# Expert-FFN phase: block tables built inside both path branches, two PSUM banks for the row transposes, earlier row-address loads, and simpler waits for unused blocks

A Trainium2 kernel in raw Bass, reviewed for correctness before it was run.

## The reference

~~~python
import numpy as np
import jax
import jax.numpy as jnp
def _softmax(x, axis=-1):
    return jax.nn.softmax(x, axis=axis)
def _gelu(x):
    return jax.nn.gelu(x, approximate=True)
def _silu(x):
    return jax.nn.silu(x)
def _sigmoid(x):
    return jax.nn.sigmoid(x)
def _layernorm(x, axis=-1, eps=1e-05):
    m = jnp.mean(x, axis=axis, keepdims=True)
    v = jnp.var(x, axis=axis, keepdims=True)
    return (x - m) / jnp.sqrt(v + eps)
def _scatter_add(tgt, idx, src, axis=0):
    return tgt.at[idx].add(src)
def _segment_sum(src, seg, n):
    return jax.ops.segment_sum(src, seg, n)
kernel_name = 'mk_gnn_ffn_d1_gnn_r8_f9ee32'
def setup_inputs(seed: int=0):
    np.random.seed(seed)
    _w = jnp.asarray
    def _rec_inputs():
        import jax
        import jax.numpy as jnp
        _gk = jax.random.key(seed)
        x = -0.0003713 + 1 * jax.random.normal(jax.random.fold_in(_gk, 1), (6250, 256), jnp.float32)
        src = jax.random.randint(jax.random.fold_in(_gk, 2), (200000,), 0, 6250, jnp.int32)
        dst = jnp.minimum((6250 * jax.random.uniform(jax.random.fold_in(_gk, 3), (200000,)) ** 2.0).astype(jnp.int32), 49999)
        _o = jnp.argsort(dst, stable=True)
        src = src[_o]
        dst = dst[_o]
        edge_type_16 = jax.random.randint(jax.random.fold_in(_gk, 12), (200000,), 0, 16, jnp.int32)
        return (x, src, dst, edge_type_16)
    x, src, dst, edge_type_16 = _rec_inputs()
    def _L0_gnn_setup():
        import jax, jax.numpy as jnp
        import numpy as np
        N_NODES = 6250
        N_EDGES = 100000
        HDIM = 256
        NUMRELS = 16
        def _gru_cell(x, h, w_ih, w_hh, b_ih, b_hh):
            gi = x @ w_ih.T + b_ih
            gh = h @ w_hh.T + b_hh
            i_r, i_z, i_n = jnp.split(gi, 3, axis=-1)
            h_r, h_z, h_n = jnp.split(gh, 3, axis=-1)
            r = jax.nn.sigmoid(i_r + h_r)
            z = jax.nn.sigmoid(i_z + h_z)
            n = jnp.tanh(i_n + r * h_n)
            return (1.0 - z) * n + z * h
        key = jax.random.key(seed)
        ks = jax.random.split(key, 9)
        h = jax.random.normal(ks[0], (N_NODES, HDIM), dtype=jnp.float32)
        relvectors = jax.random.normal(ks[1], (NUMRELS, HDIM), dtype=jnp.float32)
        s = 1.0 / np.sqrt(HDIM)
        w_ih = jax.random.uniform(ks[2], (3 * HDIM, HDIM), minval=-s, maxval=s, dtype=jnp.float32)
        w_hh = jax.random.uniform(ks[3], (3 * HDIM, HDIM), minval=-s, maxval=s, dtype=jnp.float32)
        b_ih = jax.random.uniform(ks[4], (3 * HDIM,), minval=-s, maxval=s, dtype=jnp.float32)
        b_hh = jax.random.uniform(ks[5], (3 * HDIM,), minval=-s, maxval=s, dtype=jnp.float32)
        edge_src = jax.random.randint(ks[6], (N_EDGES,), 0, N_NODES, dtype=jnp.int32)
        edge_dst = jax.random.randint(ks[7], (N_EDGES,), 0, N_NODES, dtype=jnp.int32)
        edge_rel = jax.random.randint(ks[8], (N_EDGES,), 0, NUMRELS, dtype=jnp.int32)
        return {'h': h, 'relvectors': relvectors, 'w_ih': w_ih, 'w_hh': w_hh, 'b_ih': b_ih, 'b_hh': b_hh, 'edge_src': edge_src, 'edge_dst': edge_dst, 'edge_rel': edge_rel}
    _L0_gnn_all = _L0_gnn_setup()
    _L0_gnn_in = {k: v for k, v in _L0_gnn_all.items() if k in ('relvectors', 'w_ih', 'w_hh', 'b_ih', 'b_hh')}
    del _L0_gnn_all
    def _L0_ffn_setup():
        import jax, jax.numpy as jnp
        import numpy as np
        B, S, D, E, H, K = (4, 512, 256, 8, 512, 2)
        key = jax.random.key(seed)
        ks = jax.random.split(key, 6)
        x = jax.random.normal(ks[0], (B, S, D), jnp.float32)
        Wg = jax.random.normal(ks[1], (D, E), jnp.float32) * 0.02
        bg = jnp.zeros((E,), jnp.float32)
        W1 = jax.random.normal(ks[2], (E, D, H), jnp.float32) * 0.02
        b1 = jnp.zeros((E, H), jnp.float32)
        W2 = jax.random.normal(ks[3], (E, H, D), jnp.float32) * 0.02
        b2 = jnp.zeros((E, D), jnp.float32)
        return {'x': x, 'Wg': Wg, 'bg': bg, 'W1': W1, 'b1': b1, 'W2': W2, 'b2': b2}
    _L0_ffn_all = _L0_ffn_setup()
    _L0_ffn_in = {k: v for k, v in _L0_ffn_all.items() if k in ('Wg', 'bg', 'W1', 'b1', 'W2', 'b2')}
    del _L0_ffn_all
    return {'x': x, 'src': src, 'dst': dst, 'edge_type_16': edge_type_16, 'L0_gnn_relvectors': _L0_gnn_in['relvectors'], 'L0_gnn_w_ih': _L0_gnn_in['w_ih'], 'L0_gnn_w_hh': _L0_gnn_in['w_hh'], 'L0_gnn_b_ih': _L0_gnn_in['b_ih'], 'L0_gnn_b_hh': _L0_gnn_in['b_hh'], 'L0_ffn_Wg': _L0_ffn_in['Wg'], 'L0_ffn_bg': _L0_ffn_in['bg'], 'L0_ffn_W1': _L0_ffn_in['W1'], 'L0_ffn_b1': _L0_ffn_in['b1'], 'L0_ffn_W2': _L0_ffn_in['W2'], 'L0_ffn_b2': _L0_ffn_in['b2']}
def reference(x, src, dst, edge_type_16, L0_gnn_relvectors, L0_gnn_w_ih, L0_gnn_w_hh, L0_gnn_b_ih, L0_gnn_b_hh, L0_ffn_Wg, L0_ffn_bg, L0_ffn_W1, L0_ffn_b1, L0_ffn_W2, L0_ffn_b2):
    import jax
    import jax.numpy as jnp
    def _L0_gnn_ref(h, relvectors, w_ih, w_hh, b_ih, b_hh, edge_src, edge_dst, edge_rel):
        import jax, jax.numpy as jnp
        import numpy as np
        N_NODES = 6250
        N_EDGES = 100000
        HDIM = 256
        NUMRELS = 16
        def _gru_cell(x, h, w_ih, w_hh, b_ih, b_hh):
            gi = x @ w_ih.T + b_ih
            gh = h @ w_hh.T + b_hh
            i_r, i_z, i_n = jnp.split(gi, 3, axis=-1)
            h_r, h_z, h_n = jnp.split(gh, 3, axis=-1)
            r = jax.nn.sigmoid(i_r + h_r)
            z = jax.nn.sigmoid(i_z + h_z)
            n = jnp.tanh(i_n + r * h_n)
            return (1.0 - z) * n + z * h
        msg = h[edge_src] + relvectors[edge_rel]
        red = jax.ops.segment_sum(msg, edge_dst, num_segments=h.shape[0])
        return _gru_cell(red, h, w_ih, w_hh, b_ih, b_hh)
    def _L0_ffn_ref(x, Wg, bg, W1, b1, W2, b2):
        import jax, jax.numpy as jnp
        import numpy as np
        B, S, D, E, H, K = (4, 512, 256, 8, 512, 2)
        Bv, Sv, Dv = x.shape
        gate_scores = x @ Wg + bg
        _, idx = jax.lax.top_k(gate_scores, K)
        mask = jax.nn.one_hot(idx, E, dtype=x.dtype).sum(axis=-2)
        xf = x.reshape(-1, Dv)
        mf = mask.reshape(-1, E)
        h = jax.nn.gelu(jnp.einsum('td,edh->teh', xf, W1) + b1[None], approximate=False)
        y = jnp.einsum('teh,ehd->ted', h, W2) + b2[None]
        out = jnp.einsum('ted,te->td', y, mf)
        return out.reshape(Bv, Sv, Dv)
    x = x + _L0_gnn_ref(_layernorm(x, axis=-1), L0_gnn_relvectors, L0_gnn_w_ih, L0_gnn_w_hh, L0_gnn_b_ih, L0_gnn_b_hh, src, dst, edge_type_16)
    x = x + _L0_ffn_ref(_layernorm(x, axis=-1)[None], L0_ffn_Wg, L0_ffn_bg, L0_ffn_W1, L0_ffn_b1, L0_ffn_W2, L0_ffn_b2)[0]
    return x
_drawn_inputs = setup_inputs
def setup_inputs(seed=0):
    import zlib
    import numpy as np
    out = dict(_drawn_inputs(seed))
    spreads = {'L0_ffn_bg': (0.0, 0.1), 'L0_ffn_b1': (0.0, 0.374), 'L0_ffn_b2': (0.0, 0.1)}
    factors = {'L0_gnn_b_ih': 6.475, 'L0_gnn_b_hh': 7.141}
    for name, (base, spread) in spreads.items():
        noise = np.random.default_rng([zlib.crc32(name.encode()), seed]).standard_normal(out[name].shape)
        drawn = base * np.exp(spread * noise) if base else spread * noise
        out[name] = jnp.asarray(drawn.astype(out[name].dtype))
    for name, factor in factors.items():
        out[name] = (out[name] * factor).astype(out[name].dtype)
    return out
~~~

## The kernel before

This version passed the check below.

Parts that the change does not touch are left out, as marked.

~~~python
from contextlib import ExitStack
from math import ceil, floor, sqrt
import numpy as np
import concourse.bass as bass
from concourse import mybir
F32 = mybir.dt.float32
BF16 = mybir.dt.bfloat16
F16 = mybir.dt.float16
F32R = mybir.dt.float32r
I32 = mybir.dt.int32
I16 = mybir.dt.int16
U8 = mybir.dt.uint8
U32 = mybir.dt.uint32
ALU = mybir.AluOpType
ACT = mybir.ActivationFunctionType
AX = mybir.AxisListType.X
ds = bass.ds
N, D, E, R = 6250, 256, 200000, 16
NE, H = 8, 512
KT = D // 128
HS = H // 128
EPS = 1e-5
UP = 2048.0
DOWN = 1.0 / UP
BIG = 1.0e6
CH = 128
GC = 4
GE = GC * CH
GROUPS = 392
RT = -(-GROUPS // 128)
WIN = 48
STEP_G = 2
SC = STEP_G * GC
PARTS = 3
PD = 2 * D
HEAD = 230
NS = (GROUPS - HEAD) // STEP_G
RING_S = 2
RING_G = RING_S * STEP_G
IDXR = 8
LEAD = 4
STEPS = GROUPS // STEP_G
HI = 49
HIS = HI + 1
ZONES = [(0, 42, 2, 3, 42), (42, 58, 2, 4, 32), (58, 82, 2, 5, 24), (82, 102, 2, 6, 20), (102, 120, 2, 7, 18),
         (120, 136, 2, 8, 16), (136, 148, 1, 5, 24), (148, 190, 1, 6, 21), (190, 226, 1, 7, 18), (226, HEAD, 1, 8, 16)]
WIDTHS = sorted({z[3] for z in ZONES})
AWX = WIDTHS[-1]
FULL = SC * R + 128 - R
GMAX = max(z[4] for z in ZONES)
IOTA = HI * AWX
MERGE = 256
ROWS_IN = 3
SUB = 125
T = 2 * SUB
TILES = N // T
LN_ROWS = 48
LN_J = 8
LN_CH = LN_ROWS // LN_J
LN_REST = N - 128 * LN_ROWS
XB = 4
HALVES = 2 * NS
FREE_FROM = HALVES - 12
SPACE = 6
CLOSE = 3
PIECES = 3
SLACK = 2000
BOUNDARY = int(N * (GE * HEAD / E) ** 2) // T
LIVE = 3 * T
LAPS = (N - 1) // LIVE
BANDS = 5
BT = TILES // BANDS
TB = 256
RS = 6528
BLOCKS = (2 * N + NE * (TB - 1)) // TB
XR = 6
WCH = 1024
WJOBS = 16
# ... lines 79 to 91 left out
GROUPED = edge_groups()
BATCHED = edge_batches()
BATCHES = len(BATCHED)
BATCH_OF = [b for b, (_, size, _) in enumerate(BATCHED) for _ in range(size)]
LAST_OF = [first + size - 1 for first, size, _ in BATCHED]
# ... lines 97 to 106 left out
BANKS = count_banks()
BANK_OF = [n for n, groups in enumerate(BANKS) for _ in groups]
# ... lines 109 to 112 left out
HEADC = max(T * (BOUNDARY + 1), max(merge_start(b) for b in range(BATCHES)) + MERGE)
RING0 = HEADC
ACOLS = HEADC + LIVE + WIN
# ... lines 116 to 159 left out
HALF_OF, PIECE_AT, ADDED_AT, ORDER, BEGIN = plan()
READ = [h + 2 for h in BEGIN]
ENDS = max(BEGIN[-1] + 14, HALVES + 4)
# ... lines 163 to 176 left out
RUNS, BW = band_runs()
# ... lines 178 to 184 left out
FREE_TILE = TILES - 1
# ... lines 186 to 226 left out
NCOL = 7 * RT + LAPS + 2 + BATCHES
NROWC = 128
def shape_constants():
    ident = np.eye(128, dtype=np.float32)
    ramp = np.tile(np.concatenate([np.arange(WIN), np.arange(R), np.zeros(128 * len(WIDTHS))]).astype(np.float32), (128, 1))
    for n, aw in enumerate(WIDTHS):
        ramp[:, WIN + R + 128 * n:WIN + R + 128 * (n + 1)] = np.arange(128)[None, :] // aw == np.arange(128)[:, None]
    twice = np.tile(np.repeat(np.arange(IOTA), 2).astype(np.float16), (128, 1))
# ... lines 235 to 243 left out
    cols += [np.tile(np.float32(LIVE) * np.arange(1, LAPS + 1, dtype=np.float32), (128, 1))]
# ... lines 245 to 253 left out
    cols = np.concatenate([cols, np.tile(rows, (128, 1)), pad.reshape(128, -1).view(np.float32)], axis=1)
    return ident, ramp, np.ascontiguousarray(cols), np.concatenate([twice, tri], axis=1)
def gnn_ffn_kernel(nc, x, src, dst, etype, rel, w_ih, w_hh, b_ih, b_hh, Wg, bg, W1, b1, W2, b2,
                   c_ident, c_ramp, c_cols, c_half, out):
    h_dram = nc.dram_tensor("h_table", [N, PD], F16).ap()
    w_dram = nc.dram_tensor("w_parts", [NE, 128, 4 * WCH], F16).ap()
    base_dram = nc.dram_tensor("base_table", [RT * 128 * GC], I32).ap()
    xs_dram = nc.dram_tensor("expert_rows", [NE * RS + TB, D + 1], F32).ap()
    with ExitStack() as ctx:
        def sb(name, shape, dt=F32):
            return ctx.enter_context(nc.sbuf_tensor(name, shape, dt))
        def sem(name):
            return ctx.enter_context(nc.semaphore(name))
# ... lines 267 to 320 left out
        with ExitStack() as third:
            def late(name, shape, dt=F32):
                return third.enter_context(nc.sbuf_tensor(name, shape, dt))
# ... lines 324 to 328 left out
            gh = late("gh", [128, 2, HS, TB], F16)
            gl = late("gl", [128, 2, HS, TB], F16)
            xh = late("xh", [128, 2, KT, TB], F16)
            xl = late("xl", [128, 2, KT, TB], F16)
            yo = late("yo", [128, 2, 2, D])
            b2bc = late("b2bc", [128, NE, D])
            b1cur = late("b1cur", [128, 2, HS])
            le = late("le", [1, BLOCKS, NE])
            len_ = late("len", [1, BLOCKS, NE])
            brow = late("brow", [1, 8, BLOCKS])
            firsts = late("firsts", [1, 2 * BLOCKS], I32)
            brow_i = late("brow_i", [1, 2 * BLOCKS], I32)
            tab = late("tab", [1, 2 * BLOCKS], I32)
            nb = late("nb", [1, 8 * NE])
            nb_i = late("nb_i", [1, 2 * NE], I32)
        with ExitStack() as first:
            def early(name, shape, dt=F32):
                return first.enter_context(nc.sbuf_tensor(name, shape, dt))
            early("h_place", [128, HI * PD], F16)
# ... lines 348 to 368 left out
        with ExitStack() as gates:
            zT = gates.enter_context(nc.sbuf_tensor("zT", [128, KT, T], F32))
# ... lines 371 to 390 left out
        with ExitStack() as keys:
            slo_i = keys.enter_context(nc.sbuf_tensor("slo_i", [128, HEAD * GC], I16))
# ... lines 393 to 398 left out
        with ExitStack() as early:
            to_slots = early.enter_context(nc.sbuf_tensor("to_slots", [GMAX, len(WIDTHS), 128], F32))
# ... lines 401 to 411 left out
        P = [ctx.enter_context(nc.psum_tensor(f"P{b}", [128, 512], F32)) for b in range(8)]
# ... lines 413 to 487 left out
        def _(sp):
# ... lines 489 to 522 left out
            for j in range(2):
                sp.dma_start(bgb[:, j * NE:(j + 1) * NE], bg.rearrange("(a e) -> a e", a=1).to_broadcast([128, NE])).then_inc(s_weights, 16)
            for to, a in ((tri, c_half[:, 2 * IOTA:2 * IOTA + 256]), (rowc, c_cols[:, NCOL:NCOL + NROWC])):
                sp.dma_start(to[:, :], a).then_inc(s_weights, 16)
# ... lines 527 to 538 left out
            for first, end, k, aw, size, c in zone_batches():
                zone = base_dram[GC * first:GC * end].rearrange("(c g k) -> g c k", g=size, k=k)
                sp.dma_start(group_i[0:size, c].unsqueeze(2), zone[:, :, 0:1], allow_slow_non_contiguous=True).then_inc(s_groups, 16)
            tail = base_dram.rearrange("(n k) -> n k", k=GC)[HEAD:GROUPS, 0:1]
            sp.dma_start(base_i[0:1, :], tail.rearrange("n k -> k n"), allow_slow_non_contiguous=True).then_inc(s_groups, 16)
# ... lines 544 to 546 left out
            for e in range(NE):
                sp.dma_start(xs_dram[e * RS:e * RS + TB, :].rearrange("(j p) q -> p j q", p=128), pads).then_inc(s_init, 16)
            def node_rows(t, i):
                return t[T * ORDER[i]:T * ORDER[i] + T, :].rearrange("(j p) d -> p j d", p=SUB)
# ... lines 551 to 581 left out
                    half = (job // NE) * 2 * WCH
                    sp.dma_start(w_dram[job % NE][:, half:half + 2 * WCH],
                                 parts[:, :, :].rearrange("p a n -> p (a n)")).then_inc(w_stored, 16)
                    if job + 1 < WJOBS:
                        load_raw(job + 1)
                if i + 1 < TILES:
                    sp.wait_ge(x2n_ready, i + 1)
                    sp.wait_ge(x_stored, 16 * (i + 1))
                    sp.dma_start(x1[:, :, :], node_rows(x, i + 1)).then_inc(x_loaded, 16)
            sp.wait_ge(tab_ready, 1)
            for n in range(2):
                sp.wait_ge(scattered[n], 64 * ((TILES + 1 - n) // 2))
            sp.wait_ge(s_init, 16 * (NE + 1))
            sp.wait_ge(x_stored, 16 * TILES)
            for b in range(BLOCKS):
                if b >= XR:
                    sp.wait_ge(y_added[b % 2], 32 * ((b - XR) // 2 + 1))
                at = sp.value_load(tab[0:1, b:b + 1], min_val=0, max_val=NE * RS)
                sp.dma_start(xrows[:, b % XR, :, :], xs_dram[ds(at, TB), :].rearrange("(j p) q -> p j q", p=128)).then_inc(x_in[b % XR], 16)
                if b == 1:
                    sp.dma_start(b2bc[:, :, :].rearrange("p e d -> p (e d)"),
                                 b2.rearrange("e d -> (e d)").rearrange("(a n) -> a n", a=1).to_broadcast([128, NE * D])).then_inc(late_loaded, 16)
            for n in range(2):
                sp.wait_ge(y_added[n], 32 * ((BLOCKS + 1 - n) // 2))
        @block.gpsimd
        def _(pool):
            nc.gpsimd.memset(acc[:, :, :], 0.0).then_inc(s_zero, 1)
# ... lines 609 to 623 left out
            def scatter(i):
                pool.wait_ge(slots_ready, i + 1)
                for c in range(2):
                    for j in range(2):
# ... lines 628 to 654 left out
            pool.wait_ge(firsts_ready, 1)
            def earlier(b):
                return [pool.value_load(firsts[0:1, n * BLOCKS + b:n * BLOCKS + b + 1], min_val=32, max_val=16 * BLOCKS)
                        for n in range(min(b, 2))]
            before = earlier(0)
            for b in range(BLOCKS):
                pool.wait_ge(y_out, b + 1)
                for n in range(min(b, 2)):
                    pool.wait_ge(y_added[n], before[n])
                for j in range(2):
                    nc.gpsimd.indirect_dma_start(
# ... lines 666 to 671 left out
        def _(act):
            def out_table(q):
# ... lines 674 to 676 left out
                o = (src_t, typ_t)[n][:, r * 128 * GC:(r * 128 + g) * GC].rearrange("p (g j) -> p g j", j=GC)
                nc.scalar.activation(o, P[2 + q % 4][:, :].rearrange("p (j g) -> p g j", j=GC)[:, 0:g, :], ACT.Copy).then_inc(s_tr_out, 1)
            def out_weights(q):
                act.wait_ge(s_tr, 3 * RT + q + 1)
                w, m = (wih_h, whh_h)[q // 3], q % 3
                nc.scalar.activation(w[:, :, m * 256:(m + 1) * 256],
                                     P[(6, 7, 2, 3, 4, 5)[q]][:, :].rearrange("p (k m) -> p k m", k=KT), ACT.Copy).then_inc(s_tr_out, 1)
            def roots(c):
                np_, nj = chunk_rows(c)
# ... lines 686 to 688 left out
            for c in range(LN_CH + 1):
# ... lines 690 to 698 left out
                if c == LN_CH:
                    act.wait_ge(s_head, 1)
                nc.scalar.activation(hs[0:np_, c * LN_J:c * LN_J + nj, 0:D], xc[0:np_, c % XB, 0:nj, :], ACT.Copy).then_inc(s_part1, 1)
                if c in (2, 3):
                    for r in range(RT):
# ... lines 704 to 706 left out
            def move_counts(n):
                act.wait_ge(counts_done, n + 1)
                nc.scalar.activation(cts[:, :], P[0][:, 256:256 + STEP_G * WIN], ACT.Copy).then_inc(cts_ready, 1)
            def move_group(g):
                groups = BANKS[BANK_OF[g]]
# ... lines 712 to 720 left out
                if n == 1:
                    nc.scalar.activation(amat[:, b % 2, :, s * aw:(s + 1) * aw],
                                         bank[:, 0:HIS * aw].rearrange("p (h w) -> p h w", w=aw), ACT.Copy).then_inc(a_moved, 1)
                else:
                    nc.scalar.activation(amat[:, b % 2, :, s * aw:(s + n) * aw].rearrange("p h (g w) -> p h g w", w=aw),
                                         bank[:, 0:n * HIS * aw].rearrange("p (g h w) -> p h g w", g=n, w=aw), ACT.Copy).then_inc(a_moved, n)
            def high_sums(b):
                act.wait_ge(a_cons, b + 1)
                if b:
                    act.wait_ge(a_merged, b)
                used = BATCHED[b][1] * BATCHED[b][2]
                nc.scalar.activation(s_h[0:used, :], P[1 + 3 * (b % 2)][0:used, 0:D], ACT.Copy).then_inc(a_high, 1)
            def copy_hT(i):
                act.wait_ge(h_trans, i + 1)
                if i:
                    act.wait_ge(gru_ready, i)
                nc.scalar.activation(h_h[:, :, :].rearrange("p k t -> p (k t)"), P[6][:, 0:KT * T], ACT.Copy, scale=DOWN).then_inc(hT_ready, 1)
            def bias_hn(i):
                act.wait_ge(hn_done, i + 1)
# ... lines 740 to 762 left out
            def high_x2(i):
                act.wait_ge(x2_trans, i + 1)
                nc.scalar.activation(x2h[:, :, :].rearrange("p k t -> p (k t)"), P[5][:, 0:KT * T], ACT.Copy).then_inc(x2h_ready, 1)
            def high_weights(job):
                if job == 0:
                    act.wait_ge(w_scales, 1)
                act.wait_ge(raw_loaded, 16 * (WJOBS + job + 1))
                if job:
                    act.wait_ge(w_stored, 16 * job)
                nc.scalar.activation(parts[:, 0, :], raw[:, :], ACT.Copy, scale=(s1_up, s2_up)[job // NE]).then_inc(w_high, 1)
            def fast():
                act.wait_ge(s_small, 1)
# ... lines 775 to 801 left out
            def general():
                act.wait_ge(s_small, 1)
                for b in range(BANDS):
                    with act.Fori(0, STEPS * BW) as v:
                        act.wait_ge(g_counts, v + (b * (STEPS * BW) + 1))
                        nc.scalar.activation(cts[:, :], P[0][:, 256:256 + STEP_G * WIN], ACT.Copy).then_inc(g_cts, 1)
                    for i in range(b * BT, b * BT + BT):
                        copy_hT(i)
# ... lines 810 to 813 left out
                        gate_n(i)
                        gate_z(i)
                        root(i)
                        high_x2(i)
            paths(act, fast, general)
            def high_rows(b):
                act.wait_ge(tx_done, b + 1)
                if b >= 2:
                    act.wait_ge(l1_done, 2 * (b - 1))
                nc.scalar.activation(xh[:, b % 2, :, :].rearrange("p k t -> p (k t)"), P[5][:, :], ACT.Copy).then_inc(xh_ready, 1)
            def gelu(b):
                if b >= 2:
                    act.wait_ge(l2_done, b - 1)
                for q in range(2):
                    p = 2 * b + q
                    act.wait_ge(l1_done, p + 1)
                    for s in (2 * q, 2 * q + 1):
                        ins = nc.scalar.activation(gT[:, b % 2, s, :], P[2 + p % 3][:, (s % 2) * TB:(s % 2 + 1) * TB], ACT.Gelu,
                                                   bias=b1cur[:, b % 2, s:s + 1], scale=z_down)
# ... lines 833 to 845 left out
        def _(dve):
# ... lines 847 to 869 left out
            def coefficients(c):
# ... lines 871 to 878 left out
                dve.wait_ge(s_ln_coef, c + 1)
            def rest(c):
                np_, nj = chunk_rows(c)
                dve.wait_ge(s_part1, c + 1)
                at = hs[0:np_, c * LN_J:c * LN_J + nj, :]
                nc.vector.tensor_tensor(at[:, :, D:PD], xc[0:np_, c % XB, 0:nj, :], at[:, :, 0:D], ALU.subtract).then_inc(s_rest1, 1)
            chunks = nat[:, 0, :, :].rearrange("p r (c e) -> p (r c) e", c=GC)
            cmax_, cmin_, base_ = [t[:, :, :].rearrange("p r c -> p (r c)") for t in (cmax, cmin, base4)]
# ... lines 887 to 898 left out
            def bases():
# ... lines 900 to 913 left out
                link(nc.vector.tensor_tensor(v[2], cmax[:, :, :], each(hi_lim), ALU.is_ge))
                nc.vector.tensor_reduce(vsum[:, :], viol[:, :, :].rearrange("p a b -> p (a b)"), AX, ALU.add).then_inc(s_viol, 1)
                link(nc.vector.tensor_tensor(lap_is[:, :, :], base_.unsqueeze(2).to_broadcast([128, RT * GC, LAPS]),
                                             laps.unsqueeze(1).to_broadcast([128, RT * GC, LAPS]), ALU.is_ge))
# ... lines 918 to 920 left out
                link(nc.vector.tensor_tensor(place[:, :, :], lap[:, :, :], each(off_row), ALU.add))
                nc.vector.tensor_copy(ident16[:, :], ident[:, :]).then_inc(s_base, 1)
                dve.wait_ge(s_violb, 1)
                link(nc.vector.tensor_scalar(ok[:, :], P[0][:, 0:1], 0.5, None, ALU.is_lt))
                nc.vector.tensor_copy(flag[:, :], P[0][0:1, 0:1])
                link(nc.vector.tensor_scalar(base_, base_, ok[:, 0:1], None, ALU.mult))
                nc.vector.tensor_tensor(chunks, chunks, base_.unsqueeze(2).to_broadcast([128, RT * GC, CH]), ALU.subtract).then_inc(s_natd, 1)
            def targets():
                for r in range(RT):
# ... lines 930 to 1071 left out
            def take_sums(i, at, clear):
# ... lines 1073 to 1076 left out
                link(nc.vector.tensor_scalar(red_h[:, :, :], sums, DOWN, None, ALU.mult))
                nc.vector.scalar_tensor_tensor(red_l[:, :, :], sums, DOWN, red_h[:, :, :], ALU.mult, ALU.subtract).then_inc(red_ready, 1)
                if clear:
                    dve.wait_ge(red_ready, i + 1)
                    link(nc.vector.memset(acc[:, :, clear:clear + T], 0.0))
            def fast_sums(i):
                t, h = ORDER[i], READ[i]
                ring_at = in_tail(t)
                if t >= BOUNDARY:
                    dve.wait_ge(acc_added, STEP_G * min(NS, h // 2))
                if t <= BOUNDARY:
                    dve.wait_ge(a_added, sum(at < h for at in ADDED_AT))
# ... lines 1089 to 1097 left out
            def low_h(i):
                dve.wait_ge(hT_ready, i + 1)
                nc.vector.scalar_tensor_tensor(h_l[:, :, :].rearrange("p k t -> p (k t)"), P[6][:, 0:KT * T], DOWN,
                                               h_h[:, :, :].rearrange("p k t -> p (k t)"), ALU.mult, ALU.subtract).then_inc(h_l_ready, 1)
            def add_rhn(i):
                dve.wait_ge(r_ready, i + 1)
# ... lines 1104 to 1140 left out
            def low_x2(i):
                dve.wait_ge(x2h_ready, i + 1)
                nc.vector.tensor_tensor(x2l[:, :, :].rearrange("p k t -> p (k t)"), P[5][:, 0:KT * T],
                                        x2h[:, :, :].rearrange("p k t -> p (k t)"), ALU.subtract).then_inc(x2l_ready, 1)
            def choose(i):
                dve.wait_ge(scores_done, i + 1)
# ... lines 1147 to 1162 left out
            def number(i):
# ... lines 1164 to 1168 left out
                link(nc.vector.tensor_reduce(slot_f[:, :], prod[:, :, :, :].rearrange("p c j e -> p (c j) e"), AX, ALU.add))
                nc.vector.tensor_copy(slots[:, i % 2, :], slot_f[:, :]).then_inc(slots_ready, 1)
            def weight_max(job):
                dve.wait_ge(raw_loaded, 16 * (job + 1))
                nc.vector.tensor_reduce(wmax[:, job:job + 1], raw[:, :], AX, ALU.max, apply_absolute_value=True).then_inc(w_maxed, 1)
            def weight_tops():
                dve.wait_ge(w_maxed, WJOBS)
                nc.vector.tensor_reduce(wtops[:, 0:1], wmax[:, 0:NE], AX, ALU.max)
                nc.vector.tensor_reduce(wtops[:, 1:2], wmax[:, NE:WJOBS], AX, ALU.max)
                nc.vector.tensor_reduce(wtops[:, 2:3], bias[:, 0:32], AX, ALU.max, apply_absolute_value=True).then_inc(w_tops, 1)
            def weight_diag():
                dve.wait_ge(w_trans, 1)
                link(nc.vector.tensor_reduce(wtop[:, :], P[5][0:3, 0:128], AX, ALU.max))
                link(nc.vector.tensor_scalar(wtop[:, :], wtop[:, :], 2.0 ** -60, None, ALU.max))
                link(nc.vector.tensor_scalar(wtop[:, :].bitcast(I32), wtop[:, :].bitcast(I32), 0x7F800000, None, ALU.bitwise_and))
                nc.vector.tensor_scalar(wdiag[:, :], ident[0:3, 0:3], wtop[:, 0:1], None, ALU.mult).then_inc(w_diag, 1)
            def weight_scales():
                dve.wait_ge(w_spread, 1)
# ... lines 1187 to 1194 left out
                nc.vector.tensor_scalar(z_down, wpow[:, 0:1], DOWN * 2.0 ** -14, None, ALU.mult)
                nc.vector.tensor_scalar(g_up, gbound[:, 3:4], 2.0 ** 15, None, ALU.mult)
                link(nc.vector.tensor_tensor(y_down, wpow[:, 1:2], gbound[:, 2:3], ALU.mult))
                nc.vector.tensor_scalar(y_down, y_down, 2.0 ** -29, None, ALU.mult).then_inc(w_scales, 1)
                dve.wait_ge(w_scales, 1)
            def low_weights(job):
                dve.wait_ge(w_high, job + 1)
                nc.vector.scalar_tensor_tensor(parts[:, 1, :], raw[:, :], (s1_up, s2_up)[job // NE], parts[:, 0, :],
                                               ALU.mult, ALU.subtract).then_inc(w_low, 1)
            before_paths = count[0]
            def fast():
                for n in range(LEAD):
                    lay_indices(n)
                build(0)
                small_weights()
                head_keys()
                for h in range(ENDS):
                    n, s = divmod(h, 2)
                    if s == 0 and 1 <= n <= NS:
# ... lines 1214 to 1253 left out
                        head_slots()
                    if pass1_at(h) is not None:
                        weight_max(pass1_at(h))
                    if h == WJOBS + 3:
                        weight_tops()
                    if h == WJOBS + 4:
                        weight_diag()
                    if h == WJOBS + 5:
                        weight_scales()
            def general():
                count[0] = before_paths
                small_weights()
                for job in range(WJOBS):
                    weight_max(job)
                weight_tops()
                weight_diag()
                weight_scales()
                nc.vector.tensor_scalar_add(ramp_w[:, :], ramp[:, 0:WIN], float(T * RUNS[0][0][0])).then_inc(g_ramp, 1)
                moved = 1
                def window(v, s, n_ramp, column):
                    dve.wait_ge(g_ramp, n_ramp)
# ... lines 1275 to 1277 left out
                    dve.wait_ge(g_onehot, v + 1)
                    nc.vector.tensor_scalar_add(ramp_w[:, :], ramp_w[:, :], float(WIN)).then_inc(g_ramp, 1)
                    dve.wait_ge(g_agg, v + 1)
                    win = acc[:, :, ds(column, WIN)]
# ... lines 1282 to 1287 left out
                for b in range(BANDS):
                    runs = RUNS[b]
                    per_step = BW + len(runs)
                    with dve.Fori(0, STEPS // RING_S) as q:
# ... lines 1292 to 1294 left out
                        with dve.Fori(0, RING_S) as r:
                            s = q * RING_S + r
                            nc.vector.tensor_tensor(types_of(onetype, 0),
                                                    typ_t[:, ds(s * SC, SC)].unsqueeze(2).to_broadcast([128, SC, R]),
                                                    ramp[:, WIN:WIN + R].unsqueeze(1).to_broadcast([128, SC, R]), ALU.is_equal).then_inc(g_type, 1)
                            done = 0
                            for n, (first, _, windows) in enumerate(runs):
# ... lines 1302 to 1307 left out
                                nc.vector.tensor_scalar_add(ramp_w[:, :], ramp_w[:, :],
                                                            float(T * (after - first) - WIN * windows)).then_inc(g_ramp, 1)
                    moved += STEPS * per_step
                    if b + 1 < BANDS:
                        dve.wait_ge(g_ramp, moved)
                        nc.vector.tensor_scalar_add(ramp_w[:, :], ramp_w[:, :],
                                                    float(T * (RUNS[b + 1][0][0] - runs[0][0]))).then_inc(g_ramp, 1)
                        moved += 1
                    for i in range(b * BT, b * BT + BT):
# ... lines 1317 to 1326 left out
                        second_norm(i, ORDER[i])
                        low_x2(i)
                        choose(i)
                        number(i)
                    at = 0
                    for _, tiles, windows in runs:
                        if windows * WIN > T * tiles:
                            link(nc.vector.memset(acc[:, :, at + T * tiles:at + windows * WIN], 0.0))
                        at += windows * WIN
            paths(dve, fast, general)
            late = [0]
            def after(ins):
                late[0] += 1
                ins.then_inc(late_chain, 1)
                dve.wait_ge(late_chain, late[0])
            def tables():
                first, lower, blocks = rowc[0:1, 0:NE], rowc[0:1, NE:NE + NE * NE], rowc[0:1, NE + NE * NE:NROWC]
                lower = lower.rearrange("p (a b) -> p a b", a=NE)
                dve.wait_ge(slots_ready, TILES)
                n_e, n_b, cum = nb[:, 0:NE], nb[:, NE:2 * NE], nb[:, 2 * NE:3 * NE]
                wide = len_[:, 0:NE, :]
                after(nc.vector.tensor_tensor(n_e, carry[0:1, :], first, ALU.subtract))
                after(nc.vector.tensor_scalar_add(nb_i[:, 0:NE], n_e, float(TB - 1)))
                after(nc.vector.tensor_scalar(nb_i[:, NE:2 * NE], nb_i[:, 0:NE], 8, None, ALU.logical_shift_right))
                after(nc.vector.tensor_copy(n_b, nb_i[:, NE:2 * NE]))
                after(nc.vector.tensor_tensor(wide, lower, n_b.unsqueeze(1).to_broadcast([1, NE, NE]), ALU.mult))
                after(nc.vector.tensor_reduce(cum, wide, AX, ALU.add))
                shape = [1, BLOCKS, NE]
                after(nc.vector.tensor_tensor(le[:, :, :], cum.unsqueeze(1).to_broadcast(shape), blocks.unsqueeze(2).to_broadcast(shape), ALU.is_le))
                of, before, past, rest, row, which = [brow[:, n, :] for n in range(6)]
                step = nb[:, 3 * NE:4 * NE]
                nc.vector.memset(step, 0.0)
                nc.vector.tensor_reduce(of, le[:, :, :], AX, ALU.add)
                after(nc.vector.tensor_scalar(which, blocks, -float(TB), None, ALU.mult))
                after(nc.vector.tensor_tensor(step[:, 0:NE - 1], carry[0:1, 1:NE], carry[0:1, 0:NE - 1], ALU.subtract))
                after(nc.vector.scalar_tensor_tensor(step, n_b, float(TB), step, ALU.mult, ALU.add))
                after(nc.vector.tensor_tensor(len_[:, :, :], le[:, :, :], step.unsqueeze(1).to_broadcast(shape), ALU.mult))
                after(nc.vector.tensor_scalar(row, which, carry[0:1, 0:1], float(-TB), ALU.add, ALU.add))
                nc.vector.tensor_scalar(past, of, float(NE) - 0.5, float(NE * RS), ALU.is_ge, ALU.mult)
                after(nc.vector.tensor_reduce(before, len_[:, :, :], AX, ALU.add))
                after(nc.vector.tensor_scalar(tab[:, BLOCKS:2 * BLOCKS], of, float(NE - 1), None, ALU.min))
                after(nc.vector.tensor_tensor(row, row, before, ALU.add))
                nc.vector.tensor_tensor(tab[:, 0:BLOCKS], row, past, ALU.max).then_inc(tab_ready, 1)
                dve.wait_ge(tab_ready, 1)
            def first_blocks():
                n_b = nb[:, NE:2 * NE]
                shape = [1, BLOCKS, NE]
                blocks = rowc[0:1, NE + NE * NE:NROWC]
                of, earlier, dead = brow[:, 0, :], brow[:, 6, :], brow[:, 7, :]
                after(nc.vector.tensor_tensor(len_[:, :, :], le[:, :, :], n_b.unsqueeze(1).to_broadcast(shape), ALU.mult))
                nc.vector.tensor_scalar(dead, of, float(NE) - 0.5, None, ALU.is_ge)
                after(nc.vector.tensor_reduce(earlier, len_[:, :, :], AX, ALU.add))
                after(nc.vector.tensor_tensor(dead, dead, blocks, ALU.mult))
                after(nc.vector.tensor_tensor(earlier, earlier, dead, ALU.max))
                nc.vector.tensor_scalar_add(brow_i[:, 0:BLOCKS], earlier, 1.0)
                after(nc.vector.tensor_copy(brow_i[:, BLOCKS:2 * BLOCKS], earlier))
                after(nc.vector.tensor_scalar(brow_i[:, :], brow_i[:, :], 1, 5, ALU.logical_shift_right, ALU.logical_shift_left))
                nc.vector.tensor_scalar(firsts[:, :], brow_i[:, :], 32.0, None, ALU.max).then_inc(firsts_ready, 1)
            which = [None] * BLOCKS
            def take_w1(b):
                which[b] = dve.value_load(tab[0:1, BLOCKS + b:BLOCKS + b + 1], min_val=0, max_val=NE - 1)
                if b >= 2:
                    dve.wait_ge(gelu_done, 2 * (b - 1))
                nc.vector.tensor_copy(b1cur[:, b % 2, :].unsqueeze(1), b1c[:, ds(which[b], 1), :]).then_inc(w1_ready, 1)
            def low_rows(b):
                dve.wait_ge(xh_ready, b + 1)
                nc.vector.tensor_tensor(xl[:, b % 2, :, :].rearrange("p k t -> p (k t)"), P[5][:, :],
                                        xh[:, b % 2, :, :].rearrange("p k t -> p (k t)"), ALU.subtract).then_inc(xl_ready, 1)
            def low_g(b):
                for q in range(2):
                    dve.wait_ge(g_high, 2 * b + q + 1)
                    nc.vector.scalar_tensor_tensor(gl[:, b % 2, 2 * q:2 * q + 2, :], gT[:, b % 2, 2 * q:2 * q + 2, :], g_up,
                                                   gh[:, b % 2, 2 * q:2 * q + 2, :], ALU.mult, ALU.subtract).then_inc(g_low, 1)
            def give(b):
                dve.wait_ge(l2_done, b + 1)
                if b == 0:
                    dve.wait_ge(late_loaded, 16)
                if b >= 2:
                    dve.wait_ge(y_added[b % 2], 32 * (b // 2))
                nc.vector.scalar_tensor_tensor(yo[:, b % 2, :, :], P[6 + b % 2][:, :].rearrange("p (j d) -> p j d", j=2), y_down,
                                               b2bc[:, ds(which[b], 1), :].to_broadcast([128, 2, D]), ALU.mult, ALU.add).then_inc(y_out, 1)
            tables()
            take_w1(0)
            take_w1(1)
            low_rows(0)
            low_rows(1)
            first_blocks()
            low_g(0)
            for b in range(BLOCKS):
                if b + 2 < BLOCKS:
                    low_rows(b + 2)
# ... lines 1418 to 1422 left out
        def _(pe):
            q = 0
            for n in (1, 2, 0):
                if n:
                    pe.wait_ge(s_natf, n)
                else:
                    pe.wait_ge(s_ones, 1)
                    pe.wait_ge(s_viol, 1)
                    nc.tensor.matmul(P[0][:, 0:1], ones[:, :], vsum[:, :], start=True, stop=True).then_inc(s_violb, 1)
                    pe.wait_ge(s_natd, 1)
                for r in range(RT):
# ... lines 1434 to 1440 left out
            for n in range(2):
                for m in range(3):
# ... lines 1443 to 1450 left out
                    q += 1
            nc.tensor.transpose(P[1][:, 0:44], bias_rows[:, :], ident[0:44, 0:44]).then_inc(s_bias, 1)
            pe.wait_ge(s_tr_out, q - RT)
            def relations():
# ... lines 1455 to 1498 left out
            def head_burst(groups):
# ... lines 1500 to 1514 left out
                for g in groups:
# ... lines 1516 to 1519 left out
                    ins.then_inc(a_group, 1)
            def head_piece(b, n, pieces, m, of):
                used = BATCHED[b][1] * BATCHED[b][2]
                if n == 0 and m == 0:
# ... lines 1524 to 1542 left out
            def transpose_h(i):
# ... lines 1544 to 1552 left out
                ins.then_inc(h_trans, 1)
            def gate(to_bank, row, which):
                halves = {"h": ((whh_h, h_h), (whh_h, h_l), (whh_l, h_h)),
                          "x": ((wih_h, red_h), (wih_h, red_l), (wih_l, red_h))}
# ... lines 1557 to 1577 left out
            def transpose_gru(i):
                pe.wait_ge(gru_ready, i + 1)
                if i:
                    pe.wait_ge(slots_ready, i)
                for j in range(2):
                    for k in range(KT):
# ... lines 1584 to 1609 left out
            def weight_transpose():
                pe.wait_ge(w_tops, 1)
                nc.tensor.transpose(P[5][0:3, 0:128], wtops[:, :], ident[:, :]).then_inc(w_trans, 1)
            def weight_spread():
                pe.wait_ge(w_diag, 1)
                nc.tensor.matmul(P[5][:, 0:3], ones3[:, :], wdiag[:, :], start=True, stop=True).then_inc(w_spread, 1)
            def fast():
                pe.wait_ge(s_small, 1)
# ... lines 1618 to 1690 left out
                        gate_in(i)
                        gate_z(i)
                        transpose_gru(i)
                        transpose_x2(i)
                        score(i)
                        rank(i)
            paths(pe, fast, general)
            def turn(b):
                pe.wait_ge(x_in[b % XR], 16 * (b // XR + 1))
                if b:
                    pe.wait_ge(xl_ready, b)
                else:
                    pe.wait_ge(slots_ready, TILES)
                for k in range(KT):
                    for j in range(2):
                        at = k * TB + j * 128
                        ins = nc.tensor.transpose(P[5][:, at:at + 128], xrows[:, b % XR, j, k * 128:(k + 1) * 128], ident[:, :])
                ins.then_inc(tx_done, 1)
            which = [None] * BLOCKS
            flat_w = w_all[:, :, :].rearrange("p e n -> p (e n)")
            def weights(b, at, size):
                return flat_w[:, ds(which[b] * (4 * WCH) + at, size)]
            def layer1(b):
                which[b] = pe.value_load(tab[0:1, BLOCKS + b:BLOCKS + b + 1], min_val=0, max_val=NE - 1)
                pe.wait_ge(xl_ready, b + 1)
                pe.wait_ge(w1_ready, b + 1)
                for s in range(HS):
# ... lines 1718 to 1727 left out
            def layer2(b):
# ... lines 1729 to 1737 left out
                ins.then_inc(l2_done, 1)
            pe.wait_ge(tab_ready, 1)
            pe.wait_ge(w_loaded, 16 * NE)
            turn(0)
# ... lines 1742 to 1749 left out
_INS = ["x", "src", "dst", "edge_type_16", "L0_gnn_relvectors", "L0_gnn_w_ih", "L0_gnn_w_hh", "L0_gnn_b_ih",
        "L0_gnn_b_hh", "L0_ffn_Wg", "L0_ffn_bg", "L0_ffn_W1", "L0_ffn_b1", "L0_ffn_W2", "L0_ffn_b2"]
def kernel(**inputs):
# ... lines 1753 to 1760 left out
    for name, a in named:
        arrays[f"in_{name}_dram"] = a
        args.append(nc.dram_tensor(f"in_{name}_dram", a.shape, _mybir.dt.from_np(a.dtype), kind="ExternalInput").ap())
    out = nc.dram_tensor("out_0_dram", (N, D), _mybir.dt.float32, kind="ExternalOutput").ap()
# ... lines 1765 to 1768 left out
~~~

## The change

The change shortens the hand-over from the graph phase to the expert FFN and loosens its pipeline. `tables()` now runs at the end of each branch, so `tab_ready` rises before the Vector engine leaves the branch, and SP loads the first two block addresses while it would otherwise wait for the scatters. The row transposes alternate between `P[5]` and `P[1]`, so block b+1 can be turned while block b is still being split into high and low halves. Unused blocks are treated like one further expert, which removes the `dead` row and two chained Vector instructions.

~~~diff
--- before.py
+++ after.py
@@ -334,9 +334,9 @@
             b2bc = late("b2bc", [128, NE, D])
             b1cur = late("b1cur", [128, 2, HS])
             le = late("le", [1, BLOCKS, NE])
             len_ = late("len", [1, BLOCKS, NE])
-            brow = late("brow", [1, 8, BLOCKS])
+            brow = late("brow", [1, 7, BLOCKS])
             firsts = late("firsts", [1, 2 * BLOCKS], I32)
             brow_i = late("brow_i", [1, 2 * BLOCKS], I32)
             tab = late("tab", [1, 2 * BLOCKS], I32)
             nb = late("nb", [1, 8 * NE])
@@ -587,17 +587,20 @@
                 if i + 1 < TILES:
                     sp.wait_ge(x2n_ready, i + 1)
                     sp.wait_ge(x_stored, 16 * (i + 1))
                     sp.dma_start(x1[:, :, :], node_rows(x, i + 1)).then_inc(x_loaded, 16)
+            def block_row(b):
+                return sp.value_load(tab[0:1, b:b + 1], min_val=0, max_val=NE * RS)
             sp.wait_ge(tab_ready, 1)
+            rows_at = [block_row(b) for b in range(2)]
             for n in range(2):
                 sp.wait_ge(scattered[n], 64 * ((TILES + 1 - n) // 2))
             sp.wait_ge(s_init, 16 * (NE + 1))
             sp.wait_ge(x_stored, 16 * TILES)
             for b in range(BLOCKS):
                 if b >= XR:
                     sp.wait_ge(y_added[b % 2], 32 * ((b - XR) // 2 + 1))
-                at = sp.value_load(tab[0:1, b:b + 1], min_val=0, max_val=NE * RS)
+                at = rows_at[b] if b < 2 else block_row(b)
                 sp.dma_start(xrows[:, b % XR, :, :], xs_dram[ds(at, TB), :].rearrange("(j p) q -> p j q", p=128)).then_inc(x_in[b % XR], 16)
                 if b == 1:
                     sp.dma_start(b2bc[:, :, :].rearrange("p e d -> p (e d)"),
                                  b2.rearrange("e d -> (e d)").rearrange("(a n) -> a n", a=1).to_broadcast([128, NE * D])).then_inc(late_loaded, 16)
@@ -819,9 +822,9 @@
             def high_rows(b):
                 act.wait_ge(tx_done, b + 1)
                 if b >= 2:
                     act.wait_ge(l1_done, 2 * (b - 1))
-                nc.scalar.activation(xh[:, b % 2, :, :].rearrange("p k t -> p (k t)"), P[5][:, :], ACT.Copy).then_inc(xh_ready, 1)
+                nc.scalar.activation(xh[:, b % 2, :, :].rearrange("p k t -> p (k t)"), P[5 - 4 * (b % 2)][:, :], ACT.Copy).then_inc(xh_ready, 1)
             def gelu(b):
                 if b >= 2:
                     act.wait_ge(l2_done, b - 1)
                 for q in range(2):
@@ -1200,8 +1203,42 @@
             def low_weights(job):
                 dve.wait_ge(w_high, job + 1)
                 nc.vector.scalar_tensor_tensor(parts[:, 1, :], raw[:, :], (s1_up, s2_up)[job // NE], parts[:, 0, :],
                                                ALU.mult, ALU.subtract).then_inc(w_low, 1)
+            late = [0]
+            def after(ins):
+                late[0] += 1
+                ins.then_inc(late_chain, 1)
+                dve.wait_ge(late_chain, late[0])
+            def tables():
+                first, lower, blocks = rowc[0:1, 0:NE], rowc[0:1, NE:NE + NE * NE], rowc[0:1, NE + NE * NE:NROWC]
+                lower = lower.rearrange("p (a b) -> p a b", a=NE)
+                dve.wait_ge(slots_ready, TILES)
+                n_e, n_b, cum = nb[:, 0:NE], nb[:, NE:2 * NE], nb[:, 2 * NE:3 * NE]
+                wide = len_[:, 0:NE, :]
+                after(nc.vector.tensor_tensor(n_e, carry[0:1, :], first, ALU.subtract))
+                after(nc.vector.tensor_scalar_add(nb_i[:, 0:NE], n_e, float(TB - 1)))
+                after(nc.vector.tensor_scalar(nb_i[:, NE:2 * NE], nb_i[:, 0:NE], 8, None, ALU.logical_shift_right))
+                after(nc.vector.tensor_copy(n_b, nb_i[:, NE:2 * NE]))
+                after(nc.vector.tensor_tensor(wide, lower, n_b.unsqueeze(1).to_broadcast([1, NE, NE]), ALU.mult))
+                after(nc.vector.tensor_reduce(cum, wide, AX, ALU.add))
+                shape = [1, BLOCKS, NE]
+                after(nc.vector.tensor_tensor(le[:, :, :], cum.unsqueeze(1).to_broadcast(shape), blocks.unsqueeze(2).to_broadcast(shape), ALU.is_le))
+                of, before, past, rest, row, which = [brow[:, n, :] for n in range(6)]
+                step = nb[:, 3 * NE:4 * NE]
+                nc.vector.memset(step, 0.0)
+                nc.vector.tensor_reduce(of, le[:, :, :], AX, ALU.add)
+                after(nc.vector.tensor_scalar(which, blocks, -float(TB), None, ALU.mult))
+                after(nc.vector.tensor_tensor(step[:, 0:NE - 1], carry[0:1, 1:NE], carry[0:1, 0:NE - 1], ALU.subtract))
+                after(nc.vector.scalar_tensor_tensor(step, n_b, float(TB), step, ALU.mult, ALU.add))
+                after(nc.vector.tensor_tensor(len_[:, :, :], le[:, :, :], step.unsqueeze(1).to_broadcast(shape), ALU.mult))
+                after(nc.vector.tensor_scalar(row, which, carry[0:1, 0:1], float(-TB), ALU.add, ALU.add))
+                nc.vector.tensor_scalar(past, of, float(NE) - 0.5, float(NE * RS), ALU.is_ge, ALU.mult)
+                after(nc.vector.tensor_reduce(before, len_[:, :, :], AX, ALU.add))
+                after(nc.vector.tensor_scalar(tab[:, BLOCKS:2 * BLOCKS], of, float(NE - 1), None, ALU.min))
+                after(nc.vector.tensor_tensor(row, row, before, ALU.add))
+                nc.vector.tensor_tensor(tab[:, 0:BLOCKS], row, past, ALU.max).then_inc(tab_ready, 1)
+                dve.wait_ge(tab_ready, 1)
             before_paths = count[0]
             def fast():
                 for n in range(LEAD):
                     lay_indices(n)
@@ -1259,10 +1296,12 @@
                     if h == WJOBS + 4:
                         weight_diag()
                     if h == WJOBS + 5:
                         weight_scales()
+                tables()
             def general():
                 count[0] = before_paths
+                late[0] = 0
                 small_weights()
                 for job in range(WJOBS):
                     weight_max(job)
                 weight_tops()
@@ -1332,53 +1371,16 @@
                     for _, tiles, windows in runs:
                         if windows * WIN > T * tiles:
                             link(nc.vector.memset(acc[:, :, at + T * tiles:at + windows * WIN], 0.0))
                         at += windows * WIN
+                tables()
             paths(dve, fast, general)
-            late = [0]
-            def after(ins):
-                late[0] += 1
-                ins.then_inc(late_chain, 1)
-                dve.wait_ge(late_chain, late[0])
-            def tables():
-                first, lower, blocks = rowc[0:1, 0:NE], rowc[0:1, NE:NE + NE * NE], rowc[0:1, NE + NE * NE:NROWC]
-                lower = lower.rearrange("p (a b) -> p a b", a=NE)
-                dve.wait_ge(slots_ready, TILES)
-                n_e, n_b, cum = nb[:, 0:NE], nb[:, NE:2 * NE], nb[:, 2 * NE:3 * NE]
-                wide = len_[:, 0:NE, :]
-                after(nc.vector.tensor_tensor(n_e, carry[0:1, :], first, ALU.subtract))
-                after(nc.vector.tensor_scalar_add(nb_i[:, 0:NE], n_e, float(TB - 1)))
-                after(nc.vector.tensor_scalar(nb_i[:, NE:2 * NE], nb_i[:, 0:NE], 8, None, ALU.logical_shift_right))
-                after(nc.vector.tensor_copy(n_b, nb_i[:, NE:2 * NE]))
-                after(nc.vector.tensor_tensor(wide, lower, n_b.unsqueeze(1).to_broadcast([1, NE, NE]), ALU.mult))
-                after(nc.vector.tensor_reduce(cum, wide, AX, ALU.add))
-                shape = [1, BLOCKS, NE]
-                after(nc.vector.tensor_tensor(le[:, :, :], cum.unsqueeze(1).to_broadcast(shape), blocks.unsqueeze(2).to_broadcast(shape), ALU.is_le))
-                of, before, past, rest, row, which = [brow[:, n, :] for n in range(6)]
-                step = nb[:, 3 * NE:4 * NE]
-                nc.vector.memset(step, 0.0)
-                nc.vector.tensor_reduce(of, le[:, :, :], AX, ALU.add)
-                after(nc.vector.tensor_scalar(which, blocks, -float(TB), None, ALU.mult))
-                after(nc.vector.tensor_tensor(step[:, 0:NE - 1], carry[0:1, 1:NE], carry[0:1, 0:NE - 1], ALU.subtract))
-                after(nc.vector.scalar_tensor_tensor(step, n_b, float(TB), step, ALU.mult, ALU.add))
-                after(nc.vector.tensor_tensor(len_[:, :, :], le[:, :, :], step.unsqueeze(1).to_broadcast(shape), ALU.mult))
-                after(nc.vector.tensor_scalar(row, which, carry[0:1, 0:1], float(-TB), ALU.add, ALU.add))
-                nc.vector.tensor_scalar(past, of, float(NE) - 0.5, float(NE * RS), ALU.is_ge, ALU.mult)
-                after(nc.vector.tensor_reduce(before, len_[:, :, :], AX, ALU.add))
-                after(nc.vector.tensor_scalar(tab[:, BLOCKS:2 * BLOCKS], of, float(NE - 1), None, ALU.min))
-                after(nc.vector.tensor_tensor(row, row, before, ALU.add))
-                nc.vector.tensor_tensor(tab[:, 0:BLOCKS], row, past, ALU.max).then_inc(tab_ready, 1)
-                dve.wait_ge(tab_ready, 1)
             def first_blocks():
                 n_b = nb[:, NE:2 * NE]
                 shape = [1, BLOCKS, NE]
-                blocks = rowc[0:1, NE + NE * NE:NROWC]
-                of, earlier, dead = brow[:, 0, :], brow[:, 6, :], brow[:, 7, :]
+                earlier = brow[:, 6, :]
                 after(nc.vector.tensor_tensor(len_[:, :, :], le[:, :, :], n_b.unsqueeze(1).to_broadcast(shape), ALU.mult))
-                nc.vector.tensor_scalar(dead, of, float(NE) - 0.5, None, ALU.is_ge)
                 after(nc.vector.tensor_reduce(earlier, len_[:, :, :], AX, ALU.add))
-                after(nc.vector.tensor_tensor(dead, dead, blocks, ALU.mult))
-                after(nc.vector.tensor_tensor(earlier, earlier, dead, ALU.max))
                 nc.vector.tensor_scalar_add(brow_i[:, 0:BLOCKS], earlier, 1.0)
                 after(nc.vector.tensor_copy(brow_i[:, BLOCKS:2 * BLOCKS], earlier))
                 after(nc.vector.tensor_scalar(brow_i[:, :], brow_i[:, :], 1, 5, ALU.logical_shift_right, ALU.logical_shift_left))
                 nc.vector.tensor_scalar(firsts[:, :], brow_i[:, :], 32.0, None, ALU.max).then_inc(firsts_ready, 1)
@@ -1389,9 +1391,9 @@
                     dve.wait_ge(gelu_done, 2 * (b - 1))
                 nc.vector.tensor_copy(b1cur[:, b % 2, :].unsqueeze(1), b1c[:, ds(which[b], 1), :]).then_inc(w1_ready, 1)
             def low_rows(b):
                 dve.wait_ge(xh_ready, b + 1)
-                nc.vector.tensor_tensor(xl[:, b % 2, :, :].rearrange("p k t -> p (k t)"), P[5][:, :],
+                nc.vector.tensor_tensor(xl[:, b % 2, :, :].rearrange("p k t -> p (k t)"), P[5 - 4 * (b % 2)][:, :],
                                         xh[:, b % 2, :, :].rearrange("p k t -> p (k t)"), ALU.subtract).then_inc(xl_ready, 1)
             def low_g(b):
                 for q in range(2):
                     dve.wait_ge(g_high, 2 * b + q + 1)
@@ -1404,9 +1406,8 @@
                 if b >= 2:
                     dve.wait_ge(y_added[b % 2], 32 * (b // 2))
                 nc.vector.scalar_tensor_tensor(yo[:, b % 2, :, :], P[6 + b % 2][:, :].rearrange("p (j d) -> p j d", j=2), y_down,
                                                b2bc[:, ds(which[b], 1), :].to_broadcast([128, 2, D]), ALU.mult, ALU.add).then_inc(y_out, 1)
-            tables()
             take_w1(0)
             take_w1(1)
             low_rows(0)
             low_rows(1)
@@ -1696,16 +1697,16 @@
                         rank(i)
             paths(pe, fast, general)
             def turn(b):
                 pe.wait_ge(x_in[b % XR], 16 * (b // XR + 1))
-                if b:
-                    pe.wait_ge(xl_ready, b)
+                if b >= 2:
+                    pe.wait_ge(xl_ready, b - 1)
                 else:
                     pe.wait_ge(slots_ready, TILES)
                 for k in range(KT):
                     for j in range(2):
                         at = k * TB + j * 128
-                        ins = nc.tensor.transpose(P[5][:, at:at + 128], xrows[:, b % XR, j, k * 128:(k + 1) * 128], ident[:, :])
+                        ins = nc.tensor.transpose(P[5 - 4 * (b % 2)][:, at:at + 128], xrows[:, b % XR, j, k * 128:(k + 1) * 128], ident[:, :])
                 ins.then_inc(tx_done, 1)
             which = [None] * BLOCKS
             flat_w = w_all[:, :, :].rearrange("p e n -> p (e n)")
             def weights(b, at, size):
~~~

## The check

The check is the build for the chip, then a run in the instruction-level simulator with its race detector on. The run must end, and the outputs must be finite and agree with the reference within bounds. The ways it can end:

A. it passes
B. a data race: two accesses to the same memory (SBUF, PSUM or DRAM) that nothing orders, a PSUM bank conflict among them
C. a semaphore race: a wait that different increments can meet, or an increment or clear that is not ordered with a wait and can change what the wait sees
D. deadlock or hang: instructions wait on each other for ever, whether the build finds the cycle, the simulator stops, or the run times out
E. NaN or inf turns up in an output or on the way
F. wrong values: finite, but they differ from the reference by more than the check allows
G. a read of memory that was never written or still holds another tile's data, or an access out of bounds
H. the build refuses the kernel: no space, an operand or instruction that the hardware rules do not allow, or a check of the builder such as low-precision accumulation
I. the chip stops the program with an error

## The review, before the run

**Transpose banks (highest risk).** `P[5 - 4 * (b % 2)]` gives bank 5 for even blocks and bank 1 for odd ones. The writer `turn`, the ACT reader `high_rows` and the DVE reader `low_rows` all use the same expression. In this phase gelu reads banks 2 to 4 (`P[2 + p % 3]`) and `give` reads 6 and 7, so bank 1 is otherwise free.

Reuse: `turn(b)` for b >= 2 waits `xl_ready >= b - 1`, which means `low_rows(0..b-2)` are done. `low_rows(b-2)` itself waited for `high_rows(b-2)`, so both readers of that bank have finished. `turn(2)` waits for 1, which is `low_rows(0)` on bank 5. `turn(3)` waits for 2, which is `low_rows(1)` on bank 1. ACT and DVE never read one bank together, because `low_rows(b)` waits `xh_ready >= b + 1`. The collision rule in the Trainium skill, "PSUM — Partial Sum Buffer", is therefore respected. All 512 columns are written (KT * TB = 2 * 256) before the full-bank Copy.

**First use of bank 1.** The head sums use `P[1 + 3 * (b % 2)]`. `turn(1)` waits `slots_ready >= TILES` and `x_in[1]`. SP issues that load only after `tab_ready`, hence after every DVE instruction in the branch. Head merges and tail sums feed tiles that have already been numbered, and gate results feed the slots, so ACT's last reads are ordered as well.

**xh and xl, two slots.** The weaker wait in `turn` still orders `low_rows(b-2)` before `high_rows(b)` overwrites slot b % 2. `high_rows` also keeps `l1_done >= 2 * (b - 1)`, which protects both halves from layer 1 of block b-2. `turn` now needs strictly less than before, so with the PE order unchanged no new cycle appears.

**Branch copies of `tables`.** Both branches emit the same `after` sequence, and `late[0] = 0` in `general` restarts the count just as `count[0] = before_paths` does. Only one branch runs. On leaving either, `late_chain` equals the Python count that `first_blocks` continues from. `tab_ready` rises once. The Vector program order around `tables` is otherwise the same.

**Unused blocks.** BLOCKS = 14540 // 256 = 56. For block b of expert e, `earlier` is the number of blocks of lower experts. When all eight `cum` values are <= b it becomes the total number of live blocks. Unused blocks thus still wait for every live block, but two consecutive ones do not wait for one another.

They read the region at `NE * RS`. Pad rows must already be dropped by the scatter, since an expert's last block can hold some and `b2` is nonzero. Two unused blocks in flight therefore add to no row. The hazard of overlapping accumulates in the Trainium skill, "DMA: Bandwidth & Descriptors", needs common bytes.

The counts stay sound. `give(b)` waits `y_added[b % 2] >= 32 * (b // 2)`, so at most one block per parity is in flight. The largest loaded value is 32 * 28 = 896 = 16 * BLOCKS, inside `max_val`. This is the pattern that live blocks of one expert already use.

**SP loads.** `rows_at` is read after `wait_ge(tab_ready, 1)`, and `tab` is not written again. Two live loaded values are already normal on DVE (`which[0]`, `which[1]`). The data DMA still follows the `scattered`, `s_init` and `x_stored` waits.

**`brow` with 7 rows.** Indices 0 to 6 are used. The tensors after it move by 56 * 4 = 224 bytes. They share space with earlier-phase buffers, so `tab` and `nb` now cover slightly different old bytes.

**`first_blocks`.** The reduction into `earlier` is followed by a chain wait before it is read, and `le` and `n_b` are intact. There is no change of dtype or numerics.

**Least trusted place:** unused blocks overlapping in the scatter, which rests on pad indices being skipped, followed by the 224-byte shift over recycled space. The shown lines support the first, and the `slots_ready` wait in `tables` covers most of the second.

Chances: A 87%, B 6%, C 2%, D 1%, E 0.5%, F 1.5%, G 1%, H 0.7%, I 0.3%.

Forecast: A.

## The result

The version passed the check. It also gave the right result on a Trainium2 chip.

## Which parts matter

Each of these was run through the same check:

- the change without its part at lines 599 to 823 (from `at = sp.value_load(tab[0:1, b:b + 1], min_val=0, max_val=NE * RS)`) of the kernel before: failed with a data race ("PsumBankConflict: PSUM bank conflict (core 0): Activation READ(P5) and the earlier DVE READ(P5) both use PSUM bank 5, partitions 0-31, and nothing orders them: the earlier instruction is DVE instruction #2430 and engine Activation is only synchronized with DVE instructions through #2427. Two engines may not access one 2048-byte PSUM bank within the same 32-partition quadrant at the same time, reads included and whether or not their bytes overlap (here partitions 0-127 on DVE and 0-127 on Activation): the bank is one single-ported RAM per partition and th")
- the change without its part at lines 1336 to 1380 (from `paths(dve, fast, general)`) of the kernel before: was refused by the build ("IndexError: index 7 for dimension 1 is out of range [0, 7) for [1, 7, 56]. Note bass does not support negative indexing. /   line 1803, in kernel: gnn_ffn_kernel(nc, *args, out) /   line 848, in gnn_ffn_kernel: @block.vector")

## Why

**Row-transpose banks.** `P[5 - 4 * (b % 2)]` gives bank 5 for even blocks and bank 1 for odd ones. It stands in all three places that touch the data: `turn`, `high_rows` and `low_rows`. Within one block the order is `tx_done`, then `xh_ready`, then `xl_ready`.

Across blocks the guard is `pe.wait_ge(xl_ready, b - 1)`, which means `low_rows(b-2)` is done. That is the last reader of the bank that `turn(b)` overwrites. `high_rows(b)` waits `tx_done >= b + 1`, so the same wait also keeps it behind `low_rows(b-2)`, which reads that bank and the same slot of `xh`.

The first run with a part left out tests this; the part also holds SP's `at = ...` line, which touches no PSUM. Without the part at lines 599 to 823, `high_rows` reads `P[5]` for every block, while `turn` and `low_rows` alternate. For odd b, `high_rows(b)` then meets `low_rows(b-1)` on bank 5, and `xl_ready >= b - 1` does not cover that one. At b = 1, `turn` waits only for `slots_ready` and `x_in`, so no printed wait orders the two reads (the PE and ACT call order in this phase is in lines left out).

The report fits: "Activation READ(P5) and the earlier DVE READ(P5) both use PSUM bank 5". It does not print which block the two instructions belong to. In this code the relaxed wait rests on the alternation in all three functions; of the three, the run took it out of `high_rows`. Relaxing it with one shared bank would let `turn(1)` write while block 0 is still being split (not run).

**`tables()` in both branches.** `tables` calls `after` fifteen times, so the Python count is 15 at the end of `fast`. `late[0] = 0` starts `general` from zero, and it too ends at 15. Only one branch executes, so `late_chain` is 15 when `first_blocks` begins, and its first wait asks for 16.

Without the reset the Python count would be 30 after `general`. `first_blocks` would then wait for 31 with the semaphore at 16, and would hang even on the fast path (not run). The passing run reached its end, which supports the count for the branch it took.

**`brow` with seven rows.** The largest index used is now 6. The second run keeps the old `first_blocks` and is refused: "index 7 for dimension 1 is out of range [0, 7) for [1, 7, 56]". It shows that the smaller tensor and the removal of `dead` belong together. It stopped at that error, so it says nothing about the wait values.

**Unused blocks.** The rows number 2 * 6250 = 12500, so there are 49 to 56 live blocks and at most seven unused ones. For an unused block all eight `cum` values satisfy `is_le`, so `earlier` is the total of live blocks. `(earlier + 1) >> 1` and `earlier >> 1`, each shifted left by 5, are 32 times the even and the odd blocks among them.

An unused block thus waits for all live blocks, but two consecutive unused ones may overlap. `give` waits `y_added[b % 2] >= 32 * (b // 2)`, which leaves at most one block per parity in flight.

**Early addresses.** `rows_at` is loaded after `sp.wait_ge(tab_ready, 1)`. The data DMA still follows the `scattered`, `s_init` and `x_stored` waits.

**What stays open.** No run shows which branch executed or how many unused blocks the data gave. The lines with the final scatter's indices are left out, so the harmless overlap of unused blocks is supported by inference from the pad rows, and by the pass if the data gave at least two such blocks, not by a printed line.

## On a chip

The version also gave the right result on a Trainium2 chip, so no difference from the simulator is shown for these inputs. Not shown are the path branch not taken, other counts of unused blocks and other timings; that follows from the code's two branches and data-dependent block count, and no run covers it.

## The review in hindsight

The forecast was right. The deciding step was the count for bank reuse: "`turn(b)` for b >= 2 waits `xl_ready >= b - 1`, which means `low_rows(0..b-2)` are done", checked at b = 2 and b = 3 for both banks.

One reason was too narrow. "ACT and DVE never read one bank together, because `low_rows(b)` waits `xh_ready >= b + 1`" covers `low_rows(b)` against `high_rows` of block b and of earlier blocks, not of later ones. The conflict in the run with a part left out is between ACT and DVE reads that nothing orders, which the lines place across neighbouring blocks. What excludes it is that neighbouring blocks use different banks, and that `turn` orders blocks two apart. The review had both facts but did not join them there.

The review also noted that `late_chain` equals the Python count, without saying that a missing reset would hang the fast path too.

Its least trusted place, the overlap of unused blocks, caused no failure. That place still rests on lines left out.

## What to carry to other kernels

When a PSUM tile goes from one bank to two and a wait is relaxed by one trip, list every engine that touches it and check that the writer and all readers choose the bank by the same expression. Check pairs of neighbouring trips as well as each trip alone: a read on one engine against an unordered read on another, in one bank and quadrant, is already a conflict, as the run above shows and as the Trainium skill's "PSUM — Partial Sum Buffer" states. When a scratch tensor loses a row, search for every index into it: a stale index past the end stopped the build here, but one that is still in range and now names another row would not trip that check.
